# A change to a kernel

A Trainium2 kernel in raw Bass. Each change is traced through the code before it is run; then its result is given, and at the end why.

## The inputs

From the reference program:

~~~python
kernel_name = 'mk_macaron_d1_jaxref_r8_30e8dd'
_drawn_inputs = setup_inputs
def setup_inputs(seed: int=0):
    np.random.seed(seed)
    _w = jnp.asarray
    def _L0_attn_setup():
        import jax, jax.numpy as jnp
        import numpy as np
        B, T, D = (4, 256, 128)
        NUM_HEADS, HEAD_DIM = (16, 64)
        ROPE_THETA = 10000.0
        def precompute_freqs_cis(dim, max_seq_len, theta=10000.0):
            inv_freq = 1.0 / theta ** (jnp.arange(0, dim, 2, dtype=jnp.float32) / dim)
            freqs = jnp.outer(jnp.arange(max_seq_len, dtype=jnp.float32), inv_freq)
            return (jnp.cos(freqs), jnp.sin(freqs))
        def apply_rotary_emb(x, cos, sin):
            c = cos[None, None, :, :]
            s = sin[None, None, :, :]
            x1, x2 = jnp.split(x.astype(jnp.float32), 2, axis=-1)
            return jnp.concatenate([x1 * c - x2 * s, x1 * s + x2 * c], axis=-1).astype(x.dtype)
        key = jax.random.key(seed)
        ks = jax.random.split(key, 5)
        scale = 1.0 / np.sqrt(D)
        return {'x': jax.random.normal(ks[0], (B, T, D), dtype=jnp.float32), 'wq': jax.random.normal(ks[1], (NUM_HEADS * HEAD_DIM, D), dtype=jnp.float32) * scale, 'wk': jax.random.normal(ks[2], (NUM_HEADS * HEAD_DIM, D), dtype=jnp.float32) * scale, 'wv': jax.random.normal(ks[3], (NUM_HEADS * HEAD_DIM, D), dtype=jnp.float32) * scale, 'wo': jax.random.normal(ks[4], (D, NUM_HEADS * HEAD_DIM), dtype=jnp.float32) * scale}
    _L0_attn_in = _L0_attn_setup()
    def _L0_ffn_setup():
        import jax, jax.numpy as jnp
        import numpy as np
        DIM = 128
        HIDDEN = 384
        SCALE = 1.0 / 127.0
        def _dequant(w_int, dtype):
            return w_int.astype(dtype) * jnp.asarray(SCALE, dtype)
        key = jax.random.key(seed)
        k_x, k_g, k_u, k_d = jax.random.split(key, 4)
        x = jax.random.normal(k_x, (4, 256, DIM), dtype=jnp.float32)
        w_gate = jax.random.randint(k_g, (HIDDEN, DIM), -127, 128, dtype=jnp.int32)
        w_up = jax.random.randint(k_u, (HIDDEN, DIM), -127, 128, dtype=jnp.int32)
        w_down = jax.random.randint(k_d, (DIM, HIDDEN), -127, 128, dtype=jnp.int32)
        return {'x': x, 'w_gate': w_gate, 'w_up': w_up, 'w_down': w_down}
    _L0_ffn_in = _L0_ffn_setup()
    _d = {'L0_attn_x': _L0_attn_in['x'], 'L0_attn_wq': _L0_attn_in['wq'], 'L0_attn_wk': _L0_attn_in['wk'], 'L0_attn_wv': _L0_attn_in['wv'], 'L0_attn_wo': _L0_attn_in['wo'], 'L0_ffn_w_gate': _L0_ffn_in['w_gate'], 'L0_ffn_w_up': _L0_ffn_in['w_up'], 'L0_ffn_w_down': _L0_ffn_in['w_down']}
    _x0 = _d['L0_attn_x']
    _d['L0_attn_x'] = jax.random.normal(jax.random.fold_in(jax.random.key(seed), 1), (4, 1024, 128), dtype=_x0.dtype)
    del _x0
    return _d
def setup_inputs(seed=0):
    import zlib
    import numpy as np
    out = dict(_drawn_inputs(seed))
    spreads = {}
    factors = {'L0_attn_wq': 8.0, 'L0_attn_wk': 8.0, 'L0_attn_wv': 8.0, 'L0_attn_wo': 8.0}
    for name, (base, spread) in spreads.items():
        noise = np.random.default_rng([zlib.crc32(name.encode()), seed]).standard_normal(out[name].shape)
        drawn = base * np.exp(spread * noise) if base else spread * noise
        out[name] = jnp.asarray(drawn.astype(out[name].dtype))
    for name, factor in factors.items():
        out[name] = (out[name] * factor).astype(out[name].dtype)
    return out
~~~

## The kernel

This version passes the check below. Parts that the changes do not touch are left out, as marked.

~~~python
import concourse.bass as bass
from concourse import mybir
from collections import namedtuple
from contextlib import ExitStack
F32 = mybir.dt.float32
F32R = mybir.dt.float32r
INT32 = mybir.dt.int32
ACT = mybir.ActivationFunctionType
ALU = mybir.AluOpType
AX = mybir.AxisListType
BATCH, SEQ, DIM = 4, 1024, 128
HEADS, HEAD_DIM, HIDDEN = 16, 64, 384
TOKENS = BATCH * SEQ
ROPE_THETA = 10000.0
EPS = 1e-5
DEQUANT = 1.0 / 127.0
SCORE_SCALE = HEAD_DIM ** -0.5
P = 128
CHUNK = 512
N_CHUNKS = TOKENS // CHUNK
FF_TILES = HIDDEN // P
PAIRS = HEADS // 2
ALL_PAIRS = BATCH * PAIRS
BLOCKS = SEQ // P
HALF = HEAD_DIM // 2
MASKED = 1e30
EXP_AND_LN = "natural_log_exp_and_others"
# ... lines 28 to 30 left out
Early = namedtuple("Early", "mean_full centred_done square_done var_full ln_done rstd_done xn_done high_done low_done "
                            "centred square xn rstd xn_high xn_low mean_of eps_col normalised")
def some(count):
    return not isinstance(count, int) or count > 0
def settle(engine):
    engine.nop(nofuse=True)
def for_each(engine, count, body):
    body(0)
    if count > 1:
        with engine.Fori(1, count) as i:
            body(i)
def part_of(n):
    c, r = divmod(n, 3)
    return c, min(r, 1), c * CHUNK + max(r - 1, 0) * 256, CHUNK if r == 0 else 256
def early_mean(nc, early, c, x, bank):
    nc.tensor.matmul(bank, early.mean_of, x[:, c * CHUNK:(c + 1) * CHUNK], start=True, stop=True).then_inc(early.mean_full, 1)
def early_centre(nc, dve, early, c, x, bank):
    dve.wait_ge(early.mean_full, c + 1)
    nc.vector.tensor_tensor(early.centred[c], x[:, c * CHUNK:(c + 1) * CHUNK], bank, ALU.subtract).then_inc(early.centred_done, 1)
def early_square(nc, act, early, c):
    act.wait_ge(early.centred_done, c + 1)
    if some(c):
        act.wait_ge(early.var_full, c)
    nc.scalar.activation(early.square, early.centred[c], ACT.Square).then_inc(early.square_done, 1)
def early_variance(nc, pe, early, c, bank):
    pe.wait_ge(early.square_done, c + 1)
    nc.tensor.matmul(bank, early.mean_of, early.square, start=True, stop=True).then_inc(early.var_full, 1)
def early_rstd(nc, act, early, c, bank):
    act.wait_ge(early.var_full, c + 1)
    if some(c):
        act.wait_ge(early.xn_done, c)
    nc.scalar.activation(early.rstd, bank, ACT.Ln, bias=early.eps_col).then_inc(early.ln_done, 1)
    act.wait_ge(early.ln_done, c + 1)
    nc.scalar.activation(early.rstd, early.rstd, ACT.Exp, scale=-0.5).then_inc(early.rstd_done, 1)
def early_normalise(nc, dve, early, c):
    dve.wait_ge(early.rstd_done, c + 1)
    if some(c):
        dve.wait_ge(early.low_done, c)
    nc.vector.tensor_tensor(early.xn, early.centred[c], early.rstd, ALU.mult).then_inc(early.xn_done, 1)
    dve.wait_ge(early.xn_done, c + 1)
    nc.vector.tensor_copy(early.xn_high[c], early.xn).then_inc(early.high_done, 1)
    dve.wait_ge(early.high_done, c + 1)
    nc.vector.tensor_tensor(early.xn_low[c], early.xn, early.xn_high[c].bitcast(F32), ALU.subtract).then_inc(early.low_done, 1)
def project_unit(nc, out, n, w_qk, xn_cur):
    c, t, x0, w = part_of(n)
    half, xs = slice(t * P, (t + 1) * P), slice(x0, x0 + w)
    nc.tensor.matmul(out[:, 0:w], w_qk[:, 0, half], xn_cur[:, 0, xs], start=True, stop=False)
    nc.tensor.matmul(out[:, 0:w], w_qk[:, 0, half], xn_cur[:, 1, xs], start=False, stop=False)
    return nc.tensor.matmul(out[:, 0:w], w_qk[:, 1, half], xn_cur[:, 0, xs], start=False, stop=True)
def project_v_unit(nc, bank, n, w_v, xn_cur):
    for b in range(2):
        out, keys = bank[:, 256 * b:256 * (b + 1)], slice((2 * n + b) * P, (2 * n + b + 1) * P)
        nc.tensor.matmul(out, xn_cur[:, 0, keys], w_v[:, 0, :], start=True, stop=False)
        nc.tensor.matmul(out, xn_cur[:, 0, keys], w_v[:, 1, :], start=False, stop=False)
        last = nc.tensor.matmul(out, xn_cur[:, 1, keys], w_v[:, 0, :], start=False, stop=True)
    return last
# ... lines 87 to 99 left out
def sum_half(unit, o):
    unit.tensor_tensor(o.rotated[:], o.terms[:], o.cross[:], ALU.add).then_inc(o.sum_done, 1)
def round_half(nc, o, c):
    nc.scalar.activation(o.parts[:, 0, :, c * CHUNK:(c + 1) * CHUNK], o.rotated[:], ACT.Copy).then_inc(o.high_done, 1)
def low_half(unit, o, c):
    cols = slice(c * CHUNK, (c + 1) * CHUNK)
    unit.tensor_tensor(o.parts[:, 1, :, cols], o.rotated[:], o.parts[:, 0, :, cols].bitcast(F32),
                       ALU.subtract).then_inc(o.low_done, 1)
def rows_of(o, head, part, cols):
    rows = slice(HALF * head, HALF * (head + 1))
    return o.parts[rows, part, :, cols].bitcast(F32)
def fill_qk(queue, o, u, c, h):
    cols = slice(c * CHUNK, (c + 1) * CHUNK)
    for part in range(2):
        to = slice(HEAD_DIM * part, HEAD_DIM * (part + 1))
        queue.dma_start(o.q_hl[u][h][to, cols].bitcast(F32), rows_of(o, h, part, cols)).then_inc(o.filled_qk[u][c], 16)
        queue.dma_start(o.k_hh[u][h][to, cols].bitcast(F32), rows_of(o, 2 + h, 0, cols)).then_inc(o.filled_qk[u][c], 16)
def fill_low(queue, o, u, h):
    queue.dma_start(o.k_low[u][h][0:HEAD_DIM, :].bitcast(F32), rows_of(o, 2 + h, 1, slice(0, SEQ))).then_inc(o.filled_low[u], 16)
def macaron_half(nc, tag, x, x_rest_arrived, weights, mean_of, eps_col, mem_a, mem_b, banks, xn_out,
                 x_out, stored, ahead, o, early):
    (gate_high, gate_low), (up_high, up_low), w_down = weights
    with ExitStack() as ctx:
        def sem(name):
            return ctx.enter_context(nc.semaphore(f"{tag}_{name}"))
        def sb(name, shape, dt=F32):
            return ctx.enter_context(nc.sbuf_tensor(f"{tag}_{name}", shape, dt))
# ... lines 127 to 147 left out
        FIRST_V = (0, 1, 3, 2)
        K = FF_TILES
        PAIRS_OF_CHUNKS = N_CHUNKS // 2
        def cols(c):
            return bass.ds(c * CHUNK, CHUNK)
        def all_chunks(engine, chunk):
            for u in range(2):
                chunk(0, u, True, False)
            with engine.Fori(1, PAIRS_OF_CHUNKS - 1) as i:
                for u in range(2):
                    chunk(i, u, False, False)
            for u in range(2):
                chunk(PAIRS_OF_CHUNKS - 1, u, False, True)
        with nc.Block() as block:
            @block.tensor
            def _(pe):
                def mean_a(c):
                    if some(c):
                        pe.wait_ge(centred_a_done, c)
                    nc.tensor.matmul(mean[:], mean_of[:], x[:, cols(c)], start=True, stop=True).then_inc(mean_a_full, 1)
                def variance_a(c):
                    pe.wait_ge(square_a_done, c + 1)
                    if some(c):
                        pe.wait_ge(ln_a_done, c)
                    nc.tensor.matmul(var_a[:], mean_of[:], square_a, start=True, stop=True).then_inc(var_a_full, 1)
                def mean_b(c, a_done):
                    pe.wait_ge(x_done, c + 1)
                    pe.wait_ge(centred_a_done, a_done)
                    nc.tensor.matmul(mean[:], mean_of[:], x[:, cols(c)], start=True, stop=True).then_inc(mean_b_full, 1)
                def variance_b(c):
                    pe.wait_ge(square_b_done, c + 1)
                    if some(c):
                        pe.wait_ge(ln_b_done, c)
                    nc.tensor.matmul(var_b[:], mean_of[:], square_b, start=True, stop=True).then_inc(var_b_full, 1)
                def product(out, high, low, u, k):
                    w = slice(k * P, (k + 1) * P)
                    nc.tensor.matmul(out, high[:, w], xn_high[u], start=True, stop=False)
                    nc.tensor.matmul(out, high[:, w], xn_low[u], start=False, stop=False)
                    return nc.tensor.matmul(out, low[:, w], xn_high[u], start=False, stop=True)
                def first_v(k):
                    project_v_unit(nc, (*gate, *up)[k], FIRST_V[k], ahead.w_v, ahead.xn_cur).then_inc(o.proj_full, 1)
                def chunk(i, u, first, last):
                    c = 2 * i + u
                    def gate_up(k):
                        n, m = K * c + k, K * u + k
                        if k == 0:
                            pe.wait_ge(low_done, c + 1)
                        if not (first and m < 2):
                            pe.wait_ge(silu_done, n - 1)
                        product(gate[m % 2][:], gate_high, gate_low, u, k).then_inc(gate_full, 1)
                        if not (first and m < 2):
                            pe.wait_ge(hidden_done, n - 1)
                        product(up[m % 2][:], up_high, up_low, u, k).then_inc(up_full, 1)
                    def down_of(k):
                        n, m = K * c + k, K * u + k
                        pe.wait_ge(hidden_done, n + 1)
                        if k == 0 and not (first and u == 0):
                            pe.wait_ge(x_done, c)
                        nc.tensor.matmul(down[:], w_down[:, k, :], hidden[m % 2], start=(k == 0),
                                         stop=(k == K - 1)).then_inc(down_done, 1)
                    def project_first(n):
                        if n == 0:
                            pe.wait_ge(ahead.qk_loaded, 16)
                            pe.wait_ge(ahead.xn_loaded, 16)
                            pe.wait_ge(ln_a_done, N_CHUNKS)
                        else:
                            pe.wait_ge(o.proj_free, n)
                        project_unit(nc, var_a, n, ahead.w_qk, ahead.xn_cur).then_inc(o.proj_full, 1)
# ... lines 216 to 253 left out
                def square_of_a(c, u):
                    act.wait_ge(centred_a_done, c + 1)
                    if some(c):
                        act.wait_ge(var_a_full, c)
                    nc.scalar.activation(square_a, centred_a[u], ACT.Square).then_inc(square_a_done, 1)
                def rstd_of_a(c):
                    act.wait_ge(var_a_full, c + 1)
                    if some(c):
                        act.wait_ge(xn_a_done, c)
                    nc.scalar.activation(rstd_a, var_a[:], ACT.Ln, bias=eps_col[:, 0:1]).then_inc(ln_a_done, 1)
                    act.wait_ge(ln_a_done, c + 1)
                    nc.scalar.activation(rstd_a, rstd_a, ACT.Exp, scale=-0.5).then_inc(rstd_a_done, 1)
                def square_of_b(c, u):
                    act.wait_ge(centred_b_done, c + 1)
                    if some(c):
                        act.wait_ge(var_b_full, c)
                    nc.scalar.activation(square_b, centred_b[u], ACT.Square).then_inc(square_b_done, 1)
                def rstd_of_b(c):
                    act.wait_ge(var_b_full, c + 1)
                    if some(c):
                        act.wait_ge(xn_b_done, c)
                    nc.scalar.activation(rstd_b[:], var_b[:], ACT.Ln, bias=eps_col[:, 0:1]).then_inc(ln_b_done, 1)
                    act.wait_ge(ln_b_done, c + 1)
                    nc.scalar.activation(rstd_b[:], rstd_b[:], ACT.Exp, scale=-0.5).then_inc(rstd_b_done, 1)
                def chunk(i, u, first, last):
                    c = 2 * i + u
                    def silu_of(k):
                        n, m = K * c + k, K * u + k
                        act.wait_ge(gate_full, n + 1)
                        if not (first and m < 2):
                            act.wait_ge(hidden_done, n - 1)
                        nc.scalar.activation(silu[m % 2], gate[m % 2][:], ACT.Silu).then_inc(silu_done, 1)
# ... lines 286 to 301 left out
                def keep_first_v(k):
                    act.wait_ge(o.proj_full, 6 + k + 1)
                    if k == 0:
                        act.wait_ge(low_done, N_CHUNKS)
                    if k == 3:
                        act.wait_ge(var_b_full, N_CHUNKS)
                    nc.scalar.activation(mem_b[:, FIRST_V[k], :], (*gate, *up)[k][:], ACT.Copy).then_inc(first_v_kept, 1)
# ... lines 309 to 323 left out
            def xn_parts_of_b(engine, unit, c, u, last_sent):
                engine.wait_ge(rstd_b_done, c + 1)
                unit.tensor_tensor(xn_b[u], centred_b[u], rstd_b[:], ALU.mult).then_inc(xn_b_done, 1)
                engine.wait_ge(xn_b_done, c + 1)
                if some(last_sent):
                    engine.wait_ge(stored[u], last_sent)
                settle(engine)
                unit.tensor_copy(xn_b_parts[u][:, 0, :], xn_b[u]).then_inc(xn_b_high_done, 1)
                engine.wait_ge(xn_b_high_done, c + 1)
                unit.tensor_tensor(xn_b_parts[u][:, 1, :], xn_b[u], xn_b_parts[u][:, 0, :].bitcast(F32),
                                   ALU.subtract).then_inc(xn_b_low_done, 1)
            @block.vector
            def _(dve):
                def centre_a(c, u):
                    dve.wait_ge(mean_a_full, c + 1)
                    if some(c - 1):
                        dve.wait_ge(xn_a_done, c - 1)
                    nc.vector.tensor_tensor(centred_a[u], x[:, cols(c)], mean[:], ALU.subtract).then_inc(centred_a_done, 1)
                def normalise_a(c, u):
                    dve.wait_ge(rstd_a_done, c + 1)
                    if some(c):
                        dve.wait_ge(low_done, c)
                    nc.vector.tensor_tensor(xn_a, centred_a[u], rstd_a, ALU.mult).then_inc(xn_a_done, 1)
                    dve.wait_ge(xn_a_done, c + 1)
                    dve.wait_ge(up_full, K * (c - 1))
                    nc.vector.tensor_copy(xn_high[u], xn_a).then_inc(high_done, 1)
                    dve.wait_ge(high_done, c + 1)
                    nc.vector.tensor_tensor(xn_low[u], xn_a, xn_high[u].bitcast(F32), ALU.subtract).then_inc(low_done, 1)
                def centre_b(c, u):
                    dve.wait_ge(mean_b_full, c + 1)
                    if some(c - 1):
                        dve.wait_ge(xn_b_done, c - 1)
                    nc.vector.tensor_tensor(centred_b[u], x[:, cols(c)], mean[:], ALU.subtract).then_inc(centred_b_done, 1)
                def chunk(i, u, first, last):
                    c = 2 * i + u
                    def hidden_of(k):
                        n, m = K * c + k, K * u + k
                        dve.wait_ge(silu_done, n + 1)
                        dve.wait_ge(up_full, n + 1)
                        if not (first and m < 2):
                            dve.wait_ge(down_done, n - 1)
                        nc.vector.tensor_tensor(hidden[m % 2], silu[m % 2], up[m % 2][:], ALU.mult).then_inc(hidden_done, 1)
                    def rope_first(n):
                        if n == 0:
                            dve.wait_ge(o.tables_arrived, 32)
                        dve.wait_ge(o.proj_full, n + 1)
                        rope_unit(nc, dve, o, var_a, n, 0, 1)
                        if n == 2:
                            sum_first(0)
                    def sum_first(c):
                        dve.wait_ge(o.proj_free, 3 * c + 3)
                        if c == 1:
                            dve.wait_ge(o.low_done, 1)
                        sum_half(nc.vector, o)
# ... lines 378 to 408 left out
            if norm_b:
                @block.gpsimd
                def _(pool):
                    def body(i):
                        for u in range(2):
                            c = 2 * i + u
                            pool.wait_ge(low_done, c + 5)
                            settle(pool)
                            xn_parts_of_b(pool, nc.gpsimd, c, u, 16 * i)
                    def last_body(i):
                        for u in range(2):
                            xn_parts_of_b(pool, nc.gpsimd, 2 * i + u, u, 16 * i)
                            if u == 0:
                                pool.wait_ge(o.high_done, 1)
                                settle(pool)
                                low_half(nc.gpsimd, o, 0)
                    pool.wait_ge(low_done, 2)
                    for h in range(2):
                        nc.gpsimd.memset(o.k_low[0][h][HEAD_DIM:P, :].bitcast(F32), 0.0).then_inc(o.zeros_done, 1)
                    pool.wait_ge(o.zeros_done, 2)
                    pool.wait_ge(ahead.w_arrived, 16 * (PAIRS // 2))
                    for n in range(PAIRS // 2):
                        if n == 2:
                            pool.wait_ge(low_done, 3)
                        pairs = slice(2 * n, 2 * n + 2)
                        nc.gpsimd.tensor_copy(w_parts[:, pairs, 0, :], ahead.w_plain[:, pairs, :]).then_inc(w_high_done, 1)
                        pool.wait_ge(w_high_done, n + 1)
                        nc.gpsimd.tensor_tensor(w_parts[:, pairs, 1, :], ahead.w_plain[:, pairs, :],
                                                w_parts[:, pairs, 0, :].bitcast(F32), ALU.subtract).then_inc(w_low_done, 1)
                    for_each(pool, PAIRS_OF_CHUNKS - 2, body)
                    last_body(PAIRS_OF_CHUNKS - 2)
            @block.sync
            def _(sp):
                def store_xn(i, u):
                    c = 2 * i + u
                    sp.wait_ge(xn_b_low_done, c + 1)
                    sp.dma_start(xn_out[:, :, cols(c)], xn_b_parts[u][:].bitcast(F32)).then_inc(stored[u], 16)
                def body(i):
                    for u in range(2):
                        c = 2 * i + u
                        if norm_b:
                            store_xn(i, u)
                        else:
                            sp.wait_ge(x_done, c + 1)
                            sp.dma_start(x_out[:, cols(c)], x[:, cols(c)]).then_inc(stored[u], 16)
                if norm_b:
                    for n in range(PAIRS // 2):
                        sp.wait_ge(w_low_done, n + 1)
                        for pair in (2 * n, 2 * n + 1):
                            sp.dma_start(ahead.w_out[pair], w_parts[:, pair, :, :].bitcast(F32)).then_inc(w_stored, 16)
                body(0)
                if norm_b:
                    sp.wait_ge(w_stored, 16 * PAIRS)
                    for u in range(2):
                        sp.wait_ge(stored[u], 16)
                    sp.dma_start(ahead.w_qk[:].bitcast(F32), ahead.w_out[0][:, :, 0:256]).then_inc(ahead.qk_loaded, 16)
                    sp.dma_start(ahead.w_v[:].bitcast(F32), ahead.w_out[0][:, :, 256:512]).then_inc(ahead.v_loaded, 16)
                    sp.dma_start(ahead.xn_cur[:].bitcast(F32), xn_out[:, :, 0:SEQ]).then_inc(ahead.xn_loaded, 16)
                if norm_b:
                    with sp.Fori(1, PAIRS_OF_CHUNKS - 2) as i:
                        body(i)
                    store_xn(PAIRS_OF_CHUNKS - 2, 0)
                    sp.wait_ge(o.low_done, 1)
                    for h in range(2):
                        fill_qk(sp, o, 0, 0, h)
                    sp.wait_ge(o.proj_full, 6)
                    sp.dma_start(ahead.w_qk[:].bitcast(F32), ahead.w_out[1][:, :, 0:256]).then_inc(ahead.qk_loaded, 16)
                    store_xn(PAIRS_OF_CHUNKS - 2, 1)
                    sp.wait_ge(o.low_done, 2)
                    fill_low(sp, o, 0, 0)
                    fill_qk(sp, o, 0, 1, 0)
                else:
                    with sp.Fori(1, PAIRS_OF_CHUNKS - 1) as i:
                        body(i)
                    body(PAIRS_OF_CHUNKS - 1)
                if x_out is not None:
                    for u in range(2):
                        sp.wait_ge(stored[u], 16 * PAIRS_OF_CHUNKS)
def attention(nc, x, last_xn, xn_dram, xn_stored, inv_dram, wo_pairs, ahead_of, o, constants,
              turned_mem, v_stage, wide_banks, banks, early):
    tri_mask, ident = constants
    w_split, w_qk, w_v, xn_cur = ahead_of.w_out, ahead_of.w_qk, ahead_of.w_v, ahead_of.xn_cur
    qk_loaded, v_loaded, xn_loaded = ahead_of.qk_loaded, ahead_of.v_loaded, ahead_of.xn_loaded
    ctx = ExitStack()
    with ctx:
        def sb(name, shape, dt=F32):
            return ctx.enter_context(nc.sbuf_tensor(name, shape, dt))
        def sem(name):
            return ctx.enter_context(nc.semaphore(name))
# ... lines 498 to 504 left out
        TILES = [(0, 1, 6, 7), (2, 3, 4, 5)]
        OFFSET = [[P * sum(b + 1 for b in tiles[:r]) for r in range(4)] for tiles in TILES]
        WIDTH = P * sum(b + 1 for b in TILES[0])
        UNITS = [(h, r) for h in range(2) for r in (3, 2, 1, 0)]
        NU = 2 * len(UNITS)
        KEYS = [tiles[3] + 1 for tiles in TILES]
        NK = sum(KEYS)
        TURNS = [[(0, (0,)), (0, (1,)), (1, (0,)), (1, (1,))] + [(j, (0, 1)) for j in range(2, 8)],
                 [(j, (h,)) for j in range(4) for h in range(2)] + [(4, (0, 1)), (5, (0, 1))]]
        RING = [[0, 1, 2, 3, 4, 5, 7, 9, 10, 11], [12, 13, 14, 15, 16, 17, 18, 19, 21, 23]]
        RING_SUM, RING_OUT = [6, 20], [22, 8]
        NR = 24
        N_QK, N_LOW = 16 * 8, 16 * 2
# ... lines 518 to 533 left out
        AHEAD_UNITS = [(0, n) for n in range(6)] + [(None, n) for n in range(4)] + [(1, n) for n in range(6)]
        def ahead_unit(u, n):
            return AHEAD_UNITS.index((u, n)) + 1
        def proj_unit(p2, u, n):
            return 16 * p2 + 10 * u + n + 1
        def v_unit(quad, n):
            return 16 * quad + 6 + n + 1
        def rows_at(g, j):
            return [r for r, block in enumerate(TILES[g]) if block >= j]
        def unit(p, g, k):
            return NU * p + 8 * g + k + 1
        def ring_count(p, at):
            return NR * p + at + 1
        def bank_count(p, at):
            return NR // 2 * p + at // 2 + 1
        def part_of_probs(g, k):
            h, r = UNITS[k]
            return probs[g][:, h, OFFSET[g][r]:OFFSET[g][r] + P * (TILES[g][r] + 1)]
        def scores_at(g, k):
            block = TILES[g][UNITS[k][1]]
            x0 = P if block == 4 else 0
            return x0, x0 + P * (block + 1)
# ... lines 556 to 558 left out
            def project(p2, u, n, ahead=False):
                if n == 0:
                    pe.wait_ge(qk_loaded, 16 * (2 * p2 + u + 1))
                    if u == 0:
                        pe.wait_ge(xn_loaded, 16 if not some(p2 - 1) else 16 * p2)
                if not ahead:
                    pe.wait_ge(proj_free, proj_unit(p2, u, n) - 1)
                elif n >= 2:
                    pe.wait_ge(proj_free, n + 5)
                project_unit(nc, (out_bank, proj_bank)[n % 2] if ahead else proj_bank, n, w_qk, xn_cur).then_inc(proj_full, 1)
            def project_v(quad, n):
                if n == 0:
                    pe.wait_ge(v_loaded, 16 * (quad + 1))
                pe.wait_ge(proj_free, v_unit(quad, n) - 1)
                project_v_unit(nc, proj_bank, n, w_v, xn_cur).then_inc(proj_full, 1)
# ... lines 574 to 589 left out
            def may_write(p, at):
                if some(bank_count(p, at) - 1):
                    pe.wait_ge(ring_free[at % 2], bank_count(p, at) - 1)
# ... lines 593 to 621 left out
            def turn_sums(p, g, signals=1):
                at = RING_SUM[g]
                pe.wait_ge(inv_done, 2 * p + g + 1)
                may_write(p, at)
                nc.tensor.transpose(ring[at % 2][:, 0:P], inv[g][:], ident[:]).then_inc(ring_full, signals)
            def project_out(p, i, u, g, at, of):
                if g == 0:
                    pe.wait_ge(wo_loaded[u], 16 * (i + 1))
                pe.wait_ge(head_done, 2 * p + g + 1)
                may_write(of, at)
                nc.tensor.matmul(ring[at % 2][:], wo_cur[:, u, :], head_out[:], start=True, stop=True).then_inc(ring_full, 1)
# ... lines 633 to 635 left out
                def ahead(n):
                    if has_next2:
                        project(i + 1, u, n)
                def ahead_v(n):
                    if has_next2 and u == 0:
                        project_v(i + 1, n)
# ... lines 642 to 738 left out
        def _(act):
            def keep_v(quad, n, copied):
                act.wait_ge(proj_full, v_unit(quad, n))
                if n == 0:
                    for u in range(2):
                        act.wait_ge(v_copied[u], copied)
                nc.scalar.activation(v_stage[:, 2 * n:2 * n + 2, :], proj_bank.rearrange("p (b d) -> p b d", b=2),
                                     ACT.Copy).then_inc(proj_free, 1)
            def exponential(p, g, k):
                h, r = UNITS[k]
                col = slice(4 * h + r, 4 * h + r + 1)
                act.wait_ge(scores_taken, unit(p, g, k))
                settle(act)
                own = part_of_probs(g, k)
                nc.scalar.activation(own, own, ACT.Exp, bias=neg_max[g][:, col], scale=-1.0,
                                     accum_out=sums[g][:, col]).then_inc(probs_done, 1)
            def keep_turned(p, u, g, t, signals=1):
                j, heads = TURNS[g][t]
                at, w = RING[g][t], P * len(rows_at(g, j))
                act.wait_ge(ring_full, ring_count(p, at))
                if some(NK * p + KEYS[0] * g + j - 3):
                    act.wait_ge(out_step, NK * p + KEYS[0] * g + j - 3)
                slot = (NK * u + KEYS[0] * g + j) % 4
                to = slice(heads[0] * w, (heads[-1] + 1) * w)
                nc.scalar.activation(turned[:, slot, to], ring[at % 2][:, 0:w * len(heads)],
                                     ACT.Copy).then_inc(ring_free[at % 2], signals)
            def keep_sums(p, g, signals=1):
                at = RING_SUM[g]
                act.wait_ge(ring_full, ring_count(p, at))
                if some(p):
                    act.wait_ge(inv_spread[g], 16 * 2 * p)
                nc.scalar.activation(inv_rows[g][:], ring[at % 2][0:8, 0:P], ACT.Copy).then_inc(ring_free[at % 2], signals)
# ... lines 771 to 773 left out
                def ahead_v(n):
                    if has_next2 and u == 0:
                        keep_v(i + 1, n, 16 * (i + 1))
                def next_exponential(k):
                    if has_next:
                        exponential(p + 1, 0, k)
                    elif k < 2:
                        early_square(nc, act, early, k)
                    elif k < 4:
                        early_rstd(nc, act, early, k - 2, proj_bank)
# ... lines 784 to 837 left out
        def _(dve):
            def rope(p2, u, n, ahead=False):
                dve.wait_ge(proj_full, ahead_unit(u, n) if ahead else proj_unit(p2, u, n))
                rope_unit(nc, dve, o, (out_bank, proj_bank)[n % 2] if ahead else proj_bank, n, 2 * (2 * p2 + u), 5 if ahead and n == 5 else 1)
            def max_of(p, g, k):
# ... lines 843 to 847 left out
                x0, x1 = scores_at(g, k)
                settle(dve)
                nc.vector.tensor_tensor_reduce(out=part_of_probs(g, k), in0=wide_banks[k % 2][:, x0:x1],
                                               in1=tri_mask[:, SEQ - (x1 - x0):], scale=1.0, scalar=3e38, op0=ALU.add,
                                               op1=ALU.min, accum_out=neg_max[g][:, col]).then_inc(scores_taken, 1)
            def keep_turned(p, u, g, t, signals=1):
                j, heads = TURNS[g][t]
                at, w = RING[g][t], P * len(rows_at(g, j))
                dve.wait_ge(ring_full, ring_count(p, at))
                if some(NK * p + KEYS[0] * g + j - 3):
                    dve.wait_ge(out_step, NK * p + KEYS[0] * g + j - 3)
                slot = (NK * u + KEYS[0] * g + j) % 4
                to = slice(heads[0] * w, (heads[-1] + 1) * w)
                nc.vector.tensor_copy(turned[:, slot, to], ring[at % 2][:, 0:w * len(heads)]).then_inc(ring_free[at % 2], signals)
            def invert(p, g):
                dve.wait_ge(probs_done, unit(p, g, 7))
                if some(p):
                    dve.wait_ge(ring_full, ring_count(p - 1, RING_SUM[g]))
                nc.vector.reciprocal(inv[g][:, 0:8], sums[g][:]).then_inc(inv_done, 1)
            def normalise(p, g):
                dve.wait_ge(inv_spread[g], 16 * 2 * (p + 1))
                dve.wait_ge(out_step, NK * p + KEYS[0] + KEYS[1] * g)
                nc.vector.tensor_tensor(head_out[:], out_bank[:], inv_sum[g][:], ALU.mult).then_inc(head_done, 1)
            def add_to_x(batch, g, at, of):
                dve.wait_ge(ring_full, ring_count(of, at))
                if g == 1:
                    cols = bass.ds(batch * SEQ + 2 * P, CHUNK)
                    nc.vector.tensor_tensor(x[:, cols], ring[at % 2][:], x[:, cols], ALU.add).then_inc(ring_free[at % 2], 1)
                else:
                    low, high = bass.ds(batch * SEQ, 256), bass.ds(batch * SEQ + 6 * P, 256)
                    nc.vector.tensor_tensor(x[:, low], ring[at % 2][:, 0:256], x[:, low], ALU.add)
                    nc.vector.tensor_tensor(x[:, high], ring[at % 2][:, 256:512], x[:, high], ALU.add).then_inc(ring_free[at % 2], 1)
# ... lines 880 to 882 left out
                def ahead(n):
                    if has_next2:
                        rope(i + 1, u, n)
                def next_max(k):
                    if has_next:
                        max_of(p + 1, 0, k)
                    elif k < 2:
                        if k == 0:
                            dve.wait_ge(sum_done, 2 * ALL_PAIRS)
                        early_centre(nc, dve, early, k, x, proj_bank)
                    elif k in (4, 6):
                        early_normalise(nc, dve, early, k // 2 - 2)
# ... lines 895 to 941 left out
                pair(0, u, True, False)
            with dve.Fori(1, ALL_PAIRS // 2 - 1) as i:
                for u in range(2):
                    pair(i, u, False, False)
            for u in range(2):
                pair(ALL_PAIRS // 2 - 1, u, False, True)
            normalise(ALL_PAIRS - 1, 1)
            add_to_x(BATCH - 1, 1, 0, ALL_PAIRS)
        @block.gpsimd
        def _(pool):
            def rope_half(p2, u, c, ahead=False):
                done = 2 * (2 * p2 + u) + c
                pool.wait_ge(proj_free, (9, 16)[c] if ahead else proj_unit(p2, u, 3 * c + 2))
                pool.wait_ge(low_done, done)
                settle(pool)
                sum_half(nc.gpsimd, o)
                pool.wait_ge(sum_done, done + 1)
                if c == 0:
                    for half in range(2):
                        pool.wait_ge(filled_qk[1 - u][half], N_QK * (p2 + u))
                    pool.wait_ge(filled_low[1 - u], N_LOW * (p2 + u))
                settle(pool)
                cols = slice(c * CHUNK, (c + 1) * CHUNK)
                nc.gpsimd.tensor_copy(o.parts[:, 0, :, cols], o.rotated[:]).then_inc(high_done, 1)
                pool.wait_ge(high_done, done + 1)
                settle(pool)
                low_half(nc.gpsimd, o, c)
            def pair(i, u):
                for c in range(2):
                    rope_half(i + 1, u, c)
            for h in range(2):
                nc.gpsimd.memset(k_low[1][h][HEAD_DIM:P, :].bitcast(F32), 0.0).then_inc(zeros_done, 1)
            pool.wait_ge(zeros_done, 4)
            for c in range(2):
                rope_half(0, 1, c, ahead=True)
            for u in range(2):
                pair(0, u)
            with pool.Fori(1, ALL_PAIRS // 2 - 1) as i:
                for u in range(2):
                    pair(i, u)
        @block.sync
        def _(sp):
            def load_qk(w_index):
                sp.dma_start(w_qk[:].bitcast(F32), w_split[w_index][:, :, 0:256]).then_inc(qk_loaded, 16)
            def load_v(w_index):
                sp.dma_start(w_v[:].bitcast(F32), w_split[w_index][:, :, 256:512]).then_inc(v_loaded, 16)
            def load_xn(batch):
                sp.dma_start(xn_cur[:].bitcast(F32), xn_dram[:, :, bass.ds(batch * SEQ, SEQ)]).then_inc(xn_loaded, 16)
            def load_wo(u, w_index):
                sp.dma_start(wo_cur[:, u, :], wo_pairs[w_index]).then_inc(wo_loaded[u], 16)
            def may_fill(p):
                sp.wait_ge(low_done, 2 * p + 2)
                settle(sp)
                sp.wait_ge(scores_full, NU * (p - 1))
            def copy_v(p, quad, u):
                if some(p):
                    sp.wait_ge(proj_free, v_unit(quad, 3))
                    settle(sp)
                    if some(NK * (p - 1)):
                        sp.wait_ge(out_step, NK * (p - 1))
                sp.dma_start(v_cur[:, u, :, :], v_stage[:, :, u * P:(u + 1) * P]).then_inc(v_copied[u], 16)
            def send_inv(p, g):
                at = RING_SUM[g]
                sp.wait_ge(ring_free[at % 2], bank_count(p, at))
                sp.dma_start(inv_dram[g], inv_rows[g][:]).then_inc(inv_sent[g], 16)
            def spread_inv(p, g):
                sp.wait_ge(inv_sent[g], 16 * (p + 1))
                if some(p):
                    settle(sp)
                    sp.wait_ge(head_done, 2 * p + g - 1)
                for h in range(2):
                    sp.dma_start(inv_sum[g][HEAD_DIM * h:HEAD_DIM * (h + 1), :].rearrange("d (r q) -> d r q", r=4),
                                 inv_dram[g].rearrange("(h r) q -> h r q", h=2)[h:h + 1].to_broadcast([HEAD_DIM, 4, P])
                                 ).then_inc(inv_spread[g], 16)
            def pair(i, u, first, last):
                p = 2 * i + u
                has_next = not (last and u == 1)
                if has_next and not (first and u == 0):
                    may_fill(p + 1)
                    for c in range(2):
                        for h in range(2):
                            fill_qk(sp, o, 1 - u, c, h)
                send_inv(p, 0)
                if has_next and not (first and u == 0):
                    for h in range(2):
                        fill_low(sp, o, 1 - u, h)
                spread_inv(p, 0)
                if has_next:
                    copy_v(p + 1, i + u, 1 - u)
                    if not (first and u == 0):
                        sp.wait_ge(ring_full, ring_count(p, RING_OUT[1]))
                    load_wo(1 - u, (2 * i + u + 1) % PAIRS)
                    if not (last or (last is None and u == 1)):
                        sp.wait_ge(proj_full, proj_unit(i + 1, u, 5))
                        load_qk((2 * i + u + 3) % PAIRS)
                    if u == 1 and not (last or last is None):
                        load_v((2 * i + 4) % PAIRS)
                        load_xn((2 * i + 4) // PAIRS)
                send_inv(p, 1)
                spread_inv(p, 1)
            copy_v(0, 0, 0)
            load_wo(0, 0)
            for u in range(2):
                sp.dma_start(xn_dram[:, :, (N_CHUNKS - 2 + u) * CHUNK:(N_CHUNKS - 1 + u) * CHUNK],
                             last_xn[u]).then_inc(xn_stored[u], 16)
            sp.wait_ge(proj_full, ahead_unit(1, 5))
            load_qk(2)
            load_v(2)
            for c in range(2):
                sp.wait_ge(low_done, 2 + c + 1)
                for h in range(2):
                    fill_qk(sp, o, 1, c, h)
            for h in range(2):
                fill_low(sp, o, 1, h)
            for u in range(2):
                sp.wait_ge(xn_stored[u], 16 * N_CHUNKS // 2)
            for u in range(2):
                pair(0, u, True, False)
            with sp.Fori(1, ALL_PAIRS // 2 - 2) as i:
                for u in range(2):
                    pair(i, u, False, False)
            for u in range(2):
                pair(ALL_PAIRS // 2 - 2, u, False, None)
            for u in range(2):
                pair(ALL_PAIRS // 2 - 1, u, False, True)
def macaron(nc, x_t, w_gate_t, w_up_t, w_down_t, w_qkv, wo_pairs, cos_d, sin_d, y_t):
    xn_dram = nc.dram_tensor("xn_scratch", [P, 2, TOKENS], F32, kind="Internal").ap()
    inv_dram = [nc.dram_tensor(f"inv_scratch{g}", [8, P], F32, kind="Internal").ap() for g in range(2)]
    w_split = nc.dram_tensor("w_scratch", [PAIRS, P, 2, 512], F32, kind="Internal").ap()
    ctx = ExitStack()
    with ctx:
        def sb(name, shape, dt=F32):
            return ctx.enter_context(nc.sbuf_tensor(name, shape, dt))
        x = sb("x", [P, TOKENS])
        shared_a = sb("shared_a", [P, TOKENS])
        shared_b = sb("shared_b", [P, BLOCKS * 256])
        cos, sin = sb("cos", [P, SEQ]), sb("sin", [P, SEQ])
        split_weights = [[sb(f"w_{n}_{part}", [P, HIDDEN], F32R) for part in ("high", "low")] for n in ("gate", "up")]
        w_down = sb("w_down", [P, FF_TILES, DIM])
        mean_of, eps_col = sb("mean_of", [P, P]), sb("eps_col", [P, 1])
        tri_mask, ident = sb("tri_mask", [P, SEQ]), sb("ident", [P, P])
        xn_cur = sb("xn_cur", [P, 2, SEQ], F32R)
        w_qk = sb("w_qk", [P, 2, 256], F32R)
        w_v = sb("w_v", [P, 2, 256], F32R)
        wide_banks = [ctx.enter_context(nc.psum_tensor(f"wide{i}", [P, SEQ], F32)) for i in range(2)]
        banks = [w[:, k * CHUNK:(k + 1) * CHUNK] for w in wide_banks for k in range(2)]
        banks += [ctx.enter_context(nc.psum_tensor(f"bank{i}", [P, CHUNK], F32))[:] for i in range(4, 8)]
        def sem(name):
            return ctx.enter_context(nc.semaphore(name))
        x_arrived = [sem(f"x_arrived{c}") for c in range(2)]
        x_rest_arrived, tables_arrived = sem("x_rest_arrived"), sem("tables_arrived")
        w_arrived, qk_loaded, v_loaded, xn_loaded = (sem(n) for n in ("w_arrived", "qk_loaded", "v_loaded", "xn_loaded"))
        terms, cross, rotated = (sb(n, [P, 2, CHUNK]) for n in ("terms", "cross", "rotated"))
        k_hh, q_hl, k_low = ([[sb(f"{n}0{h}", [P, SEQ], F32R) for h in range(2)]] for n in ("k_hh", "q_hl", "k_low"))
        o = Operands(sb("parts", [P, 2, 2, SEQ], F32R), terms, cross, rotated, k_hh, q_hl, k_low, sem("proj_full"),
                     sem("proj_free"), sem("sum_done"), sem("high_done"), sem("low_done"), sem("zeros_done"),
                     [[sem(f"filled_qk{u}{c}") for c in range(2)] for u in range(2)],
                     [sem(f"filled_low{u}") for u in range(2)], cos, sin, tables_arrived)
        first_half = ctx.enter_context(ExitStack())
        w_plain = first_half.enter_context(nc.sbuf_tensor("w_plain", [P, PAIRS, 512], F32))
        ahead = Ahead(w_plain, w_arrived, w_split, w_qk, w_v, xn_cur, qk_loaded, v_loaded, xn_loaded)
        xn_stored, x_stored = ([sem(f"{n}_stored{u}") for u in range(2)] for n in ("xn", "x"))
        mem_a = shared_a[:].rearrange("p (t n) -> p t n", n=CHUNK)
        mem_b = shared_b[:].rearrange("p (t n) -> p t n", n=CHUNK)
        v_stage = shared_b[:].rearrange("p (b d) -> p b d", d=256)
        def early_sems(tag):
            return [sem(f"{tag}_{n}") for n in ("mean_full", "centred_done", "square_done", "var_full", "ln_done",
                                                "rstd_done", "xn_done", "high_done", "low_done")]
        centred1, rstd = (first_half.enter_context(nc.sbuf_tensor(n, [P, CHUNK], F32)) for n in ("centred_a1", "rstd_a"))
        xn_high, xn_low = ([first_half.enter_context(nc.sbuf_tensor(f"{n}{u}", [P, CHUNK], F32R))[:] for u in range(2)]
                           for n in ("xn_high", "xn_low"))
        early_first = Early(*early_sems("first"), [mem_b[:, 0, :], centred1[:]], mem_b[:, 1, :], mem_b[:, 3, :], rstd[:],
                            xn_high, xn_low, mean_of[:], eps_col[:, 0:1], 1)
        early_second = Early(*early_sems("second"), [mem_b[:, 0, :], terms[:, 0, :]], mem_b[:, 1, :], mem_b[:, 3, :],
                             terms[:, 1, :], [xn_cur[:, 0, c * CHUNK:(c + 1) * CHUNK] for c in range(2)],
                             [xn_cur[:, 1, c * CHUNK:(c + 1) * CHUNK] for c in range(2)], mean_of[:], eps_col[:, 0:1], 2)
        with ExitStack() as setup:
            w_int = [setup.enter_context(nc.sbuf_tensor(f"w_int{n}", [P, HIDDEN], INT32)) for n in range(3)]
            w_float = [setup.enter_context(nc.sbuf_tensor(f"w_float{n}", [P, HIDDEN], F32)) for n in range(2)]
            arrived = [setup.enter_context(nc.semaphore(f"w_arrived{n}")) for n in range(3)]
            constants = setup.enter_context(nc.semaphore("constants"))
            dequantised, high_done, low_done = (setup.enter_context(nc.semaphore(n)) for n in (
                "dequantised", "w_high_done", "w_low_done"))
            with nc.Block() as block:
                @block.sync
                def _(sp):
                    for c in range(2):
                        sp.dma_start(x[:, c * CHUNK:(c + 1) * CHUNK], x_t[:, c * CHUNK:(c + 1) * CHUNK]).then_inc(x_arrived[c], 16)
                    for n, w in enumerate((w_gate_t, w_up_t, w_down_t)):
                        sp.dma_start(w_int[n][:], w).then_inc(arrived[n], 16)
                    sp.dma_start(x[:, 2 * CHUNK:], x_t[:, 2 * CHUNK:]).then_inc(x_rest_arrived, 16)
                    for n in range(PAIRS // 2):
                        pairs = slice(2 * n, 2 * n + 2)
                        sp.dma_start(w_plain[:, pairs, :], w_qkv[:, pairs, :]).then_inc(w_arrived, 16)
                    sp.dma_start(cos[:], cos_d).then_inc(tables_arrived, 16)
                    sp.dma_start(sin[:], sin_d).then_inc(tables_arrived, 16)
                @block.vector
                def _(dve):
                    nc.vector.memset(mean_of[:], 1.0 / DIM).then_inc(constants, 1)
                    nc.vector.memset(eps_col[:], EPS).then_inc(constants, 1)
                    nc.vector.memset(tri_mask[:], 0.0).then_inc(constants, 1)
                    nc.vector.memset(ident[:], 1.0).then_inc(constants, 1)
                    def split_weights_of(n):
                        dve.wait_ge(arrived[n], 16)
                        nc.vector.tensor_scalar(w_float[n][:], w_int[n][:], DEQUANT, None, ALU.mult).then_inc(dequantised, 1)
                        dve.wait_ge(dequantised, n + 1)
                        high, low = split_weights[n]
                        nc.vector.tensor_copy(high[:], w_float[n][:]).then_inc(high_done, 1)
                        dve.wait_ge(high_done, n + 1)
                        nc.vector.tensor_tensor(low[:], w_float[n][:], high[:].bitcast(F32), ALU.subtract).then_inc(low_done, 1)
                    for c in range(2):
                        dve.wait_ge(x_arrived[c], 16)
                        early_centre(nc, dve, early_first, c, x, (banks[5], banks[7])[c])
                        split_weights_of(c)
                    early_normalise(nc, dve, early_first, 0)
                    dve.wait_ge(arrived[2], 16)
                    nc.vector.tensor_scalar(w_down[:].rearrange("p k d -> p (k d)"), w_int[2][:], DEQUANT, None,
                                            ALU.mult).then_inc(dequantised, 1)
                    dve.wait_ge(low_done, 2)
                    dve.wait_ge(dequantised, 3)
                @block.tensor
                def _(pe):
                    pe.wait_ge(constants, 1)
                    for c in range(2):
                        pe.wait_ge(x_arrived[c], 16)
                        early_mean(nc, early_first, c, x, (banks[5], banks[7])[c])
                    for c in range(2):
                        early_variance(nc, pe, early_first, c, (banks[6], banks[4])[c])
                @block.scalar
                def _(act):
                    act.preload_act_table_set(EXP_AND_LN)
                    act.wait_ge(constants, 2)
                    for c in range(2):
                        early_square(nc, act, early_first, c)
                    for c in range(2):
                        early_rstd(nc, act, early_first, c, (banks[6], banks[4])[c])
                @block.gpsimd
                def _(pool):
                    pool.wait_ge(constants, 4)
                    nc.gpsimd.affine_select(out=ident[:], in_=ident[:], compare_op=ALU.is_equal, fill=0.0, base=0,
                                            pattern=[[1, P]], channel_multiplier=-1).then_inc(constants, 1)
                    tri = tri_mask[:, SEQ - P:]
                    nc.gpsimd.affine_select(out=tri, in_=tri, compare_op=ALU.is_ge, fill=MASKED, base=0,
                                            pattern=[[-1, P]], channel_multiplier=1).then_inc(constants, 1)
                    pool.wait_ge(constants, 6)
        weights = (*split_weights, w_down)
        macaron_half(nc, "first", x, x_rest_arrived, weights, mean_of, eps_col, mem_a, mem_b, banks, xn_dram, None,
                     xn_stored, ahead, o, early_first)
        first_half.close()
        last_xn = [mem_a[:, u:u + 2, :] for u in (4, 6)]
        attention(nc, x, last_xn, xn_dram, xn_stored, inv_dram, wo_pairs, ahead, o,
                  (tri_mask, ident), shared_a, v_stage, wide_banks, banks[4:8], early_second)
        macaron_half(nc, "second", x, None, weights, mean_of, eps_col, mem_a, mem_b, banks, None, y_t,
                     x_stored, None, None, early_second)
def kernel(L0_attn_x, L0_attn_wq, L0_attn_wk, L0_attn_wv, L0_attn_wo, L0_ffn_w_gate, L0_ffn_w_up, L0_ffn_w_down):
    import numpy as np
    import concourse.bacc as bacc
    from concourse.bass_utils import run_bass_kernel_spmd
    def per_pair(w, heads):
        return np.asarray(w).reshape(-1, heads * HEAD_DIM, DIM).transpose(0, 2, 1)
    wq, wk = (np.asarray(w).reshape(PAIRS, 2, 2, HALF, DIM) for w in (L0_attn_wq, L0_attn_wk))
    wqk = np.stack([wq, wk], axis=1).transpose(0, 5, 3, 1, 2, 4).reshape(PAIRS, DIM, 4 * HEAD_DIM)
    wv = np.repeat(per_pair(L0_attn_wv, 4), 2, axis=0)
    w_down = np.asarray(L0_ffn_w_down).T.reshape(FF_TILES, P, DIM).transpose(1, 0, 2).reshape(P, HIDDEN)
    inv_freq = (np.float32(1.0) / np.float32(ROPE_THETA) ** (np.arange(0, HEAD_DIM, 2, dtype=np.float32) / np.float32(HEAD_DIM)))
    angles = np.outer(inv_freq, np.arange(SEQ, dtype=np.float32)).astype(np.float32)
    c, s = np.cos(angles).astype(np.float32), np.sin(angles).astype(np.float32)
    to_q = np.float32(-SCORE_SCALE)
    arrays = {
        "x_t": np.ascontiguousarray(np.asarray(L0_attn_x).reshape(TOKENS, DIM).T),
        "w_gate_t": np.ascontiguousarray(np.asarray(L0_ffn_w_gate).T),
        "w_up_t": np.ascontiguousarray(np.asarray(L0_ffn_w_up).T),
        "w_down_t": np.ascontiguousarray(w_down),
        "w_qkv": np.ascontiguousarray(np.concatenate([wqk, wv], axis=2).transpose(1, 0, 2)),
        "wo_pairs": np.ascontiguousarray(np.asarray(L0_attn_wo).T.reshape(PAIRS, P, DIM)),
        "cos_d": np.ascontiguousarray(np.concatenate([c * to_q, c * to_q, c, c])),
        "sin_d": np.ascontiguousarray(np.concatenate([s * to_q, s * to_q, s, s])),
    }
    nc = bacc.Bacc("TRN2", target_bir_lowering=False, num_devices=1, dynamic_dma_scratch_size=1024)
    args = [nc.dram_tensor(n, a.shape, mybir.dt.from_np(a.dtype), kind="ExternalInput").ap() for n, a in arrays.items()]
    y_t = nc.dram_tensor("y_t", [P, TOKENS], F32, kind="ExternalOutput").ap()
    macaron(nc, *args, y_t)
    r = run_bass_kernel_spmd(nc, [arrays], core_ids=[0])
    return np.asarray(r.results[0]["y_t"]).T.reshape(BATCH, SEQ, DIM)
~~~

## The check

Each version is built for the chip and then run in the instruction-level simulator with its race detector on. The run must end, and the outputs must be finite and agree with the reference within bounds. A version can fail by a data race, a semaphore race, a deadlock, NaN or inf, wrong values, a read of memory that it has not written, or a refusal by the build. The simulator fills memory that was never written with NaN and refuses most reads of bytes that still belong to an earlier tile. The race detector takes semaphore waits and drains, with what follows from them, as order. Queue order serves between TensorE's matmuls and transposes, except in the row-tile case below; on another engine it does not order a compute instruction's write after an earlier compute instruction's read, whatever the distance. It also counts as data races, when nothing orders them, two engines on one PSUM bank and 32-partition quadrant, reads included; two matmuls from different row tiles of one tiling mode into one bank and quadrant; and two Pool instructions in which different Q7 cores both read or both write the same 16 partitions, the cores being counted from each operand's start partition. A wait on an engine's compute instruction covers its earlier compute instructions. Most reads of SBUF or PSUM bytes last written under another tensor's name are refused, padding included.

## Change 1, to the kernel above

~~~diff
--- before.py
+++ after.py
@@ -1139,6 +1139,9 @@
                 def _(dve):
                     nc.vector.memset(mean_of[:], 1.0 / DIM).then_inc(constants, 1)
                     nc.vector.memset(eps_col[:], EPS).then_inc(constants, 1)
+                    settle(dve)
+                    nc.vector.transpose(tri_mask[:, 0:128], mean_of[:])
+                    settle(dve)
                     nc.vector.memset(tri_mask[:], 0.0).then_inc(constants, 1)
                     nc.vector.memset(ident[:], 1.0).then_inc(constants, 1)
                     def split_weights_of(n):
~~~

### Trace

1. The diff has one hunk, in the vector block of the setup. After the `eps_col` memset it adds `settle(dve)`, then `nc.vector.transpose(tri_mask[:, 0:128], mean_of[:])` with no increment, then another `settle(dve)`. It touches SBUF tensors `mean_of` [128, 128] F32 and `tri_mask` [128, 1024] F32, columns 0 to 127. It touches no PSUM bank and no semaphore.

2. Semaphore counts. `constants` is raised by the memsets of `mean_of` (1), `eps_col` (2), `tri_mask` (3) and `ident` (4), then by the two `affine_select` calls (5, 6). The transpose raises nothing. `pe.wait_ge(constants, 1)`, `act.wait_ge(constants, 2)`, `pool.wait_ge(constants, 4)` and `pool.wait_ge(constants, 6)` keep their meaning. No wait gains or loses a producer, so neither a hang nor a semaphore race comes from the counts.

3. Operand legality. Both operands are SBUF F32, 128 partitions by 128 columns, starting at partition 0. The Trainium skill's VectorE page gives DVE transpose as SBUF output in 32x32 blocks, and both dimensions divide by 32. The output slice is 128 wide, inside 1024. No allocation is added.

4. Is `mean_of` written before the read? The writer is `nc.vector.memset(mean_of[:], 1.0 / DIM)`, under the same name, earlier in the same stream. The data exists in program order, so it is not a read of memory nobody writes. Whether the write is complete is a separate question, taken next.

5. What does `settle` provide? Its body is `engine.nop(nofuse=True)`. It carries no wait and is not a drain. The Trainium skill's PSUM page says a nop is a sequencer instruction, and that the sequencer waits only for earlier instructions to be dispatched, not completed. Elsewhere the kernel puts it between waits, as in `may_fill`: `sp.wait_ge(low_done, 2 * p + 2)`, `settle(sp)`, `sp.wait_ge(scores_full, ...)`. There the ordering comes from the waits. So neither new `settle` orders anything by completion.

6. The read of `mean_of`. The stream on VectorE is: memset `mean_of` (constants 1), memset `eps_col` (constants 2), nop, transpose reading `mean_of`. No `dve.wait_ge(constants, 1)` stands between them. The VectorE page warns that the pipeline flush does not make a same-engine read after write safe; it also records that one intervening DVE op removed the stale read in measurement, and the `eps_col` memset is such an op. On silicon this pair might therefore read well, but the checker counts waits and drains, and neither is present. This pair is a probable report.

7. The write of `tri_mask`. The transpose writes columns 0 to 127 of all 128 partitions; the next engine instruction, `nc.vector.memset(tri_mask[:], 0.0)`, writes columns 0 to 1023. The overlap is 128 x 512 bytes. Only a nop lies between, and the transpose has no `.then_inc` on which a wait could stand. Two writes to the same bytes are left without completion order. The surrounding code waits between dependent VectorE instructions, for example `dve.wait_ge(dequantised, n + 1)` before `tensor_copy(high[:], ...)`.

8. Do other engines meet the new accesses? TensorE reads `mean_of` from `early_mean` onwards; two reads do not conflict. Pool's `affine_select` on `tri_mask[:, SEQ - P:]` uses columns 896 to 1023, disjoint from 0 to 127, and follows `constants` at 4. `mean_of` is not rewritten in the printed code. These places close.

9. Values. If the stream runs in order, the transpose of a constant matrix puts 1/128 in columns 0 to 127 and the memset replaces it with 0.0. The mask used by `max_of` would then be the same as before. Wrong numbers or NaN are not the expected first symptom.

10. Weighing. Counts, shapes, space and final values all hold. What remains is two same-engine pairs with no wait or drain: `mean_of` written then read, and `tri_mask` written twice, the second with no engine instruction between. Both occur in the setup block, before anything else could fail. The forecast is a data race reported at the new transpose or at the memset after it; the residual doubt is whether the detector accepts VectorE queue order for these kinds of pair.

Verdict before the run: it fails with a data race (chance of passing: 13 in 100).

### Result

The version failed with a data race.

~~~text
RaceCondition: Single-core race (core 0)
READ(mean_of) without proper synchronization with prior op WRITE(mean_of) which is DVE instruction #1, but this READ is only synchronized with DVE instructions through #0.
Prior Instruction I-66 : DVE Memset out=[dt.float32@mean_of_set:[[128, 128], [1, 128]]] mode=Const constant=1006632960  update:S[constants]++1
Current Instruction I-69 : DVE StreamTranspose out=[dt.float32@tri_mask_set:[[1024, 128], [1, 128]]] in=[dt.float32@mean_of_set:[[128, 128], [1, 128]]] 
~~~

## Trying a fix

Step 6 found this fault: DVE #1, the `mean_of` memset I-66, is unordered before I-69, the StreamTranspose, whose order reaches only #0. The repair needs a wait there and, for step 7's pair, an increment and a wait, with Pool's counts raised.

~~~diff
--- before.py
+++ after.py
@@ -1141,6 +1141,8 @@
                     nc.vector.memset(eps_col[:], EPS).then_inc(constants, 1)
                     settle(dve)
-                    nc.vector.transpose(tri_mask[:, 0:128], mean_of[:])
+                    dve.wait_ge(constants, 2)
+                    nc.vector.transpose(tri_mask[:, 0:128], mean_of[:]).then_inc(constants, 1)
                     settle(dve)
+                    dve.wait_ge(constants, 3)
                     nc.vector.memset(tri_mask[:], 0.0).then_inc(constants, 1)
                     nc.vector.memset(ident[:], 1.0).then_inc(constants, 1)
@@ -1181,5 +1183,5 @@
                 @block.gpsimd
                 def _(pool):
-                    pool.wait_ge(constants, 4)
+                    pool.wait_ge(constants, 5)
                     nc.gpsimd.affine_select(out=ident[:], in_=ident[:], compare_op=ALU.is_equal, fill=0.0, base=0,
                                             pattern=[[1, P]], channel_multiplier=-1).then_inc(constants, 1)
@@ -1187,5 +1189,5 @@
                     nc.gpsimd.affine_select(out=tri, in_=tri, compare_op=ALU.is_ge, fill=MASKED, base=0,
                                             pattern=[[-1, P]], channel_multiplier=1).then_inc(constants, 1)
-                    pool.wait_ge(constants, 6)
+                    pool.wait_ge(constants, 7)
         weights = (*split_weights, w_down)
         macaron_half(nc, "first", x, x_rest_arrived, weights, mean_of, eps_col, mem_a, mem_b, banks, xn_dram, None,
~~~

The wait at 2 follows both memsets, and the wait at 3 separates the transpose from the `tri_mask` memset. That memset and `ident` then raise `constants` to 4 and 5, and Pool to 6 and 7, matching the shifted waits. TensorE's wait at 1 and ScalarE's at 2 keep their producers. No space is added. The remaining risk is a left-out reader of these tensors or a simulator rule for the transpose; passing is likely. Chance of passing: 93 in 100.

The patched version passed the check.

The pass bears out the wait at 2 before the read, together with the recounted Pool waits; the patched version was not run on a chip. A wait at 1, as TensorE has before it reads `mean_of`, would already cover the `mean_of` memset; the wait at 2 also waits for `eps_col`, which the transpose does not touch. The patch cures the fault and keeps the transpose. The wait at 3 came in the same run, so nothing shows that step 7's pair would have failed alone. Both `settle(dve)` lines remain and order nothing.

## Why change 1 failed

The stated check takes semaphore waits and drains as order, and lets queue order serve between TensorE's matmuls and transposes, except for two matmuls from different row tiles of one tiling mode into one bank and quadrant; a nop is neither a wait nor a drain. Before the change these lines needed none: each of the four memsets filled its own tensor, so no VectorE instruction among them read or rewrote what another had written.

For a chip the matter is open. The Trainium skill's VectorE page measured one intervening DVE op removing a stale read, and the `eps_col` memset is such an op; between the two writes of `tri_mask` stands no such op. Chip behaviour: not run.

The trace in hindsight. The outcome was reached by the right cause. Steps 5 and 6 decided it and hold in their finding.

Step 5 has one loose claim: "Elsewhere the kernel puts it between waits". In `exponential` and `max_of`, `settle` stands directly before the compute lines, so this holds for `may_fill` and not everywhere; the finding does not rest on it.

The result settles the doubt in step 10 for the write-then-read pair: VectorE queue order was not accepted. The double write in step 7 was never reported. Under the stated check it is likely a second race, and the patched version orders it with `dve.wait_ge(constants, 3)`.

To carry over. When a VectorE instruction is inserted that reads or overwrites bytes its neighbours write, or writes bytes they read, look for a semaphore wait or a drain that covers each such neighbour, since a nop orders nothing; a wait on a later compute instruction of the same engine covers its earlier compute instructions too. If the inserted instruction gains an increment, recount the waits on that semaphore, on every engine, that count increments after it.
